# A change to a kernel

A Trainium2 kernel in Tile for eight cores. Each change is traced through the code before it is run; then its result is given, and at the end why.

## The inputs

From the reference program:

~~~python
kernel_name = 'mk_macaron_d1_jaxref_r8_d86179'
~~~

The reference program's inputs, by name, type and shape, before any split over the cores:

~~~text
L0_attn_x: bfloat16 [2, 1024, 128]
L0_attn_W_kv_down: bfloat16 [128, 128]
L0_attn_W_k_up: bfloat16 [128, 128]
L0_attn_W_v_up: bfloat16 [128, 128]
L0_attn_W_q: bfloat16 [128, 128]
L0_attn_W_q_rope: bfloat16 [128, 32]
L0_attn_W_k_rope: bfloat16 [128, 32]
L0_attn_W_o: bfloat16 [128, 128]
L0_ffn_gate_weight: bfloat16 [32, 128]
L0_ffn_gate_up_proj: bfloat16 [32, 192, 128]
L0_ffn_down_proj: bfloat16 [32, 128, 96]
~~~

## The kernel

This version passes the check below.

~~~python
import numpy as np
import ml_dtypes
import concourse.bass as bass
from concourse import mybir
BF = mybir.dt.bfloat16
F = mybir.dt.float32
I32 = mybir.dt.int32
H = mybir.dt.float16
ACT = mybir.ActivationFunctionType
OP = mybir.AluOpType
AX = mybir.AxisListType
GROUPS = [list(range(8))]
P = 128
SCALE = 1.0 / float(np.sqrt(40.0))
BIG = -30000.0
SAFE = 60.0
EPS = 1e-5
def input_shard_spec():
    c = ("core_a", "core_b", "hbm")
    return {"L0_ffn_gate_up_proj": (c, None, None), "L0_ffn_down_proj": (c, None, None)}
def _tables():
    inv = 1.0 / 10000.0 ** (np.arange(0, 32, 2, dtype=np.float32) / 32)
    fr = np.outer(np.arange(1024, dtype=np.float32), inv)
    cos, sin = np.cos(fr), np.sin(fr)
    pcf = np.zeros((8, P, 264), np.float16)
    pcb = np.zeros((8, P, P), np.float32)
    il = np.arange(16)
    for c in range(8):
        t = 8 * np.arange(P) + c
        pcf[c, :, 0:128] = 1.0
        for base in (32, 96):
            for half in (0, 16):
                pcf[c, base + half:base + half + 16, 0:128] = cos[t].T
                pcf[c, base + half:base + half + 16, 128:256] = sin[t].T
        pcf[c, :, 256:264] = (np.arange(8) < c).astype(np.float32)[None, :]
        for base in (0, 64):
            for cp in range(8):
                for r in range(16):
                    pcb[c, base + r, cp * 16 + r] = 1.0
                    if cp > c:
                        pcb[c, base + 16 + r, cp * 16 + r] = 1.0
    cb = np.zeros((P, 276), np.float32)
    cb[:, 0:128] = np.triu(np.ones((P, P)), 1)
    r = np.arange(P)
    for h in range(4):
        cb[:, 128 + h] = np.where((r // 32) % 2 == 1, 1.0, ((r % 32) // 8 == h).astype(np.float32))
    for base in (0, 64):
        for k in range(16):
            cb[base + k, 132:148] = BIG * (k > il)
            cb[base + 16 + k, 132:148] = BIG * (k == il)
    cb[:, 148:276] = np.repeat(cb[:, 128:132], 32, axis=1)
    bf = ml_dtypes.bfloat16
    return pcf, pcb.astype(bf), cb.astype(bf)
class S:
    pass
def ln(nc, wk, x, xn, epst, mhalf):
    st = wk.tile([P, 6], F, name="ln_st")
    mv = wk.tile([P, 2], F, name="ln_mv")
    rs = wk.tile([P, 1], F, name="ln_rs")
    nc.vector.bn_stats(out=st[:], in_=x)
    nc.vector.bn_aggr(out=mv[:], in_=st[:])
    nc.gpsimd.tensor_scalar(out=rs[:], in0=mv[:, 1:2], scalar1=EPS, scalar2=None, op0=OP.add)
    nc.gpsimd.tensor_tensor(out=rs[:], in0=rs[:], in1=mhalf, op=OP.pow)
    nc.vector.tensor_scalar(out=xn, in0=x, scalar1=mv[:, 0:1], scalar2=rs[:], op0=OP.subtract, op1=OP.mult)
def load(tc, s, ins, cp):
    nc = tc.nc
    pcf_h, pcb_h, cb_h = [nc.inline_tensor(a, name=n) for a, n in zip(_tables(), ("t_pcf", "t_pcb", "t_cb"))]
    s.xb = cp.tile([P, 2, P], BF, name="xb")
    s.cb = cp.tile([P, 276], BF, name="cb")
    s.pcf = cp.tile([P, 264], H, name="pcf")
    s.pcb = cp.tile([P, P], BF, name="pcb")
    s.gw = cp.tile([32, P], BF, name="gw")
    s.wg = cp.tile([P, 2, 3, P], BF, name="wg")
    s.dn = cp.tile([P, 4, 96], BF, name="dn")
    s.wd = cp.tile([P, P], BF, name="wd")
    s.up = cp.tile([P, 288], BF, name="up")
    s.wq = cp.tile([P, P], BF, name="wq")
    s.wqr = cp.tile([P, 32], BF, name="wqr")
    s.wop = cp.tile([P, 4, P], BF, name="wop")
    gu = ins["L0_ffn_gate_up_proj"]
    for g in range(2):
        nc.scalar.dma_start(out=s.wg[:, g, :, :], in_=gu[:, g * 96:(g + 1) * 96, :].rearrange("e (kj s) d -> e kj s d", s=3))
    pid = nc.sync.partition_id()
    nc.sync.dma_start(out=s.xb[:], in_=ins["L0_attn_x"].rearrange("b (i c) d -> i b c d", c=8)[:, :, bass.ds(pid, 1), :])
    s.warm = cp.tile([P, 1], F, name="warm")
    s.cf = cp.tile([P, P], F, name="cf")
    nc.vector.memset(s.warm[:], 0.0)
    s.one = cp.tile([P, P], BF, name="one")
    nc.vector.memset(s.one[:], 1.0)
    nc.scalar.activation(out=s.warm[:], in_=s.warm[:], func=ACT.Silu)
    nc.scalar.dma_start(out=s.gw[:], in_=ins["L0_ffn_gate_weight"][:, :])
    nc.scalar.dma_start(out=s.dn[:], in_=ins["L0_ffn_down_proj"].rearrange("e d f -> d e f"))
    nc.sync.dma_start(out=s.wd[:], in_=ins["L0_attn_W_kv_down"][:, :])
    nc.sync.dma_start(out=s.up[:, 0:128], in_=ins["L0_attn_W_k_up"][:, :])
    nc.sync.dma_start(out=s.up[:, 128:256], in_=ins["L0_attn_W_v_up"][:, :])
    nc.sync.dma_start(out=s.up[:, 256:288], in_=ins["L0_attn_W_k_rope"][:, :])
    nc.sync.dma_start(out=s.pcf[:], in_=pcf_h[bass.ds(pid, 1), :, :].rearrange("o p w -> (o p) w"))
    nc.sync.dma_start(out=s.wq[:], in_=ins["L0_attn_W_q"][:, :])
    nc.sync.dma_start(out=s.wqr[:], in_=ins["L0_attn_W_q_rope"][:, :])
    nc.sync.dma_start(out=s.cb[:], in_=cb_h[:, :])
    nc.sync.dma_start(out=s.pcb[:], in_=pcb_h[bass.ds(pid, 1), :, :].rearrange("o p w -> (o p) w"))
    s.mhalf = cp.tile([P, 1], F, name="mhalf")
    nc.gpsimd.memset(s.mhalf[:], -0.5)
    nc.gpsimd.memset(s.cf[:], 1.0)
    nc.gpsimd.affine_select(out=s.cf[:], in_=s.cf[:], pattern=[[-1, P]], base=0, channel_multiplier=1, compare_op=OP.is_equal, fill=0.0)
    s.idt = cp.tile([P, P], BF, name="idt")
    nc.vector.tensor_copy(out=s.idt[:], in_=s.cf[:])
    s.idb = s.idt[:]
    s.onesb = s.one[:]
    s.ub = s.cb[:, 0:128]
    s.mq = s.cb[:, 128:132]
    s.mrhs = s.cb[:, 132:148]
    s.mqx = s.cb[:, 148:276]
def load_late(tc, ins, s):
    wo = ins["L0_attn_W_o"].rearrange("(g h r) d -> h r g d", h=4, r=8)
    for h in range(4):
        tc.nc.sync.dma_start(out=s.wop[h * 32:h * 32 + 8, :, :], in_=wo[h])
def bcast(tc, dst, src, pat, view=None, stream=None):
    with tc.collective(replica_groups=GROUPS, shared_outs=[dst], sems=1, stream=stream) as cc:
        (recv,) = cc.sems
        n = cc.remote_dma_broadcast_einops(dst if view is None else view, src, remote_sem=recv, repeat=pat)
        cc.wait_inc(recv, n, acquire=[dst])
def route_local(nc, s, wk, ps, xnt32, mask, em, rec):
    pl = ps.tile([P, 32], F, tag="misc", name="pl")
    nc.tensor.matmul(pl[:], lhsT=xnt32, rhs=s.gt[:], start=True, stop=True)
    lg = wk.tile([P, 32], F, name="lg")
    m8 = wk.tile([P, 8], F, name="m8")
    rep = wk.tile([P, 32], F, name="rep")
    sm = wk.tile([P, 1], F, name="sm")
    nc.vector.tensor_copy(out=lg[:], in_=pl[:])
    nc.vector.max(out=m8[:], in_=lg[:])
    nc.vector.match_replace(out=rep[:], in_to_replace=m8[:], in_values=lg[:], imm_value=-3.0e38)
    nc.vector.tensor_tensor(out=mask, in0=rep[:], in1=lg[:], op=OP.not_equal)
    nm = wk.tile([P, 1], F, name="nm")
    th = wk.tile([P, 32], F, name="th")
    td = wk.tile([P, 32], F, name="td")
    nc.vector.tensor_scalar(out=nm[:], in0=m8[:, 0:1], scalar1=-0.5, scalar2=None, op0=OP.mult)
    nc.scalar.activation(out=th[:], in_=lg[:], func=ACT.Tanh, scale=0.5, bias=nm[:])
    nc.vector.tensor_scalar(out=td[:], in0=th[:], scalar1=-1.0, scalar2=1.0, op0=OP.mult, op1=OP.add)
    nc.vector.reciprocal(out=td[:], in_=td[:])
    nc.vector.scalar_tensor_tensor(out=td[:], in0=th[:], scalar=1.0, in1=td[:], op0=OP.add, op1=OP.mult)
    nc.vector.scalar_tensor_tensor(out=em, in0=td[:], scalar=1.0, in1=mask, op0=OP.mult, op1=OP.mult, accum_out=sm[:])
    nc.vector.reciprocal(out=rec, in_=sm[:])
    nc.vector.tensor_scalar(out=rec, in0=rec, scalar1=0.5, scalar2=None, op0=OP.mult)
def route_global(nc, s, wk, ps, mall, b, em, wexp):
    pp = ps.tile([P, 32], F, tag="misc", name="pp")
    seq = [(s.lm[:, r, :], mall(r, b)) for r in range(8)]
    if b:
        seq += [(s.onesb, mall(r, 0)) for r in range(8)]
    for k, (a, m) in enumerate(seq):
        nc.tensor.matmul(pp[:], lhsT=a, rhs=m, start=(k == 0), stop=(k == len(seq) - 1))
    wkx = wk.tile([P, 32, 4], H, name="wkx")
    nc.vector.scalar_tensor_tensor(out=wkx[:], in0=pp[:, :, None].to_broadcast([P, 32, 4]), scalar=127.5, in1=em[:, :, None].to_broadcast([P, 32, 4]), op0=OP.is_lt, op1=OP.mult)
    pe = ps.tile([P, P], F, tag="misc", name="pe")
    nc.tensor.matmul(pe[:], lhsT=wkx[:].rearrange("p e k -> p (e k)"), rhs=s.idb, start=True, stop=True)
    nc.scalar.copy(out=wexp, in_=pe[:])
def chunk_w(s, gu, j):
    return s.wt[:].rearrange("p r f -> p (r f)")[:, bass.ds(gu * 24 + j, P, step=48)]
def general(tc, s, outs):
    nc = tc.nc
    with tc.sbuf_pool(name="g_c", bufs=1) as gp, tc.sbuf_pool(name="g_w", bufs=2) as wk, tc.psum_pool(name="g_ps", bufs=2) as ps:
        xt = gp.tile([P, 2, P], F, name="g_x")
        nc.vector.tensor_copy(out=xt[:], in_=s.xb[:])
        def lnt(b, xnt, xnt32=None):
            xn = wk.tile([P, P], F, name="g_xn")
            ln(nc, wk, xt[:, b, :], xn[:], None, s.mhalf[:])
            pt = ps.tile([P, P], F, tag="misc", name="g_pt")
            nc.tensor.transpose(pt[:], xn[:], s.cf[:])
            nc.scalar.copy(out=xnt, in_=pt[:])
            if xnt32 is not None:
                nc.vector.tensor_copy(out=xnt32, in_=pt[:])
        def moe():
            mask = gp.tile([P, 2, 32], BF, name="g_mask")
            mall = gp.tile([P, 8, 2, 32], BF, name="g_mall")
            em = gp.tile([P, 2, 32], F, name="g_em")
            rec = gp.tile([P, 2], F, name="g_rec")
            xnt = gp.tile([P, 2, P], H, name="g_xnt")
            for b in range(2):
                x32 = wk.tile([P, P], F, name="g_x32")
                lnt(b, xnt[:, b, :], x32[:])
                route_local(nc, s, wk, ps, x32[:], mask[:, b, :], em[:, b, :], rec[:, b:b + 1])
            bcast(tc, mall[:], mask[:], "R p b e -> S p R b e")
            for b in range(2):
                wexp = wk.tile([P, P], H, name="g_wexp")
                route_global(nc, s, wk, ps, lambda r, bb: mall[:, r, bb, :], b, em[:, b, :], wexp[:])
                hw = wk.tile([P, 24, P], BF, name="g_hw")
                for j in range(24):
                    pgu = ps.tile([P, 2, P], F, tag="misc", name="g_pgu")
                    for gu in range(2):
                        nc.tensor.matmul(pgu[:, gu, :], lhsT=chunk_w(s, gu, j), rhs=xnt[:, b, :], start=True, stop=True)
                    sg = wk.tile([P, P], BF, name="g_sg")
                    h = wk.tile([P, P], BF, name="g_h")
                    nc.scalar.activation(out=sg[:], in_=pgu[:, 0, :], func=ACT.Silu)
                    nc.vector.tensor_mul(h[:], pgu[:, 1, :], sg[:])
                    nc.vector.tensor_mul(hw[:, j, :], h[:], wexp[:])
                po = ps.tile([P, P], F, tag="misc", name="g_po")
                for j in range(24):
                    nc.tensor.matmul(po[:], lhsT=hw[:, j, :], rhs=chunk_d(s, j), start=(j == 0), stop=(j == 23))
                nc.vector.scalar_tensor_tensor(out=xt[:, b, :], in0=po[:], scalar=rec[:, b:b + 1], in1=xt[:, b, :], op0=OP.mult, op1=OP.add)
        def attn():
            iv = gp.tile([P, 8, P], F, name="g_iv")
            cv = gp.tile([P, 1], F, name="g_cv")
            nc.gpsimd.iota(iv[:], pattern=[[1, 8], [8, P]], base=0, channel_multiplier=-8, allow_small_or_imprecise_dtypes=True)
            nc.vector.reduce_sum(out=cv[:], in_=s.pcf[:, 256:264], axis=AX.X)
            nc.vector.tensor_scalar(out=iv[:], in0=iv[:], scalar1=cv[:], scalar2=-3.0e37, op0=OP.is_gt, op1=OP.mult)
            kl = gp.tile([P, 2, 2, P], H, name="g_kl")
            ql = gp.tile([P, 2, 2, P], H, name="g_ql")
            vl = gp.tile([P, 2, P], H, name="g_vl")
            ka = gp.tile([P, 8, 2, 2, P], H, name="g_ka")
            va = gp.tile([P, 8, 2, P], H, name="g_va")
            for b in range(2):
                xnt = wk.tile([P, P], H, name="g_xa")
                lnt(b, xnt[:])
                for base, dst in ((0, kl), (3, ql)):
                    pk = ps.tile([P, 3, P], F, tag="misc", name="g_pk")
                    for a in range(3):
                        nc.tensor.matmul(pk[:, a, :], lhsT=s.wkq[:, base + a, :], rhs=xnt[:], start=(a == 0), stop=(a == 2), skip_group_check=True)
                    ms = wk.tile([P, P], F, name="g_ms")
                    nk = wk.tile([P, 2, P], F, name="g_nk")
                    nc.vector.tensor_mul(ms[:], pk[:, 2, :], s.pcf[:, 128:256])
                    nc.vector.tensor_mul(nk[:], pk[:, 0:2, :], s.pcf[:, None, 0:128].to_broadcast([P, 2, P]))
                    nc.vector.tensor_add(dst[:, b], nk[:], ms[:, None, :].to_broadcast([P, 2, P]))
                pv = ps.tile([P, P], F, tag="misc", name="g_pv")
                nc.tensor.matmul(pv[:], lhsT=xnt[:], rhs=s.wv[:], start=True, stop=True)
                nc.scalar.copy(out=vl[:, b, :], in_=pv[:])
            bcast(tc, ka[:].rearrange("p r b a t -> p r (b a t)"), kl[:].rearrange("p b a t -> p (b a t)"), "R p f -> S p R f")
            bcast(tc, va[:].rearrange("p r b t -> p r (b t)"), vl[:].rearrange("p b t -> p (b t)"), "R p f -> S p R f")
            for b in range(2):
                at = wk.tile([P, 16, 32], BF, name="g_at")
                nc.vector.memset(at[:], 0.0)
                for h in range(16):
                    g, h4 = h // 4, h % 4
                    a, r0 = g // 2, (g % 2) * 64
                    qh = wk.tile([P, P], H, name="g_qh")
                    nc.vector.tensor_mul(qh[r0:r0 + 64], ql[r0:r0 + 64, b, a, :], s.mq[r0:r0 + 64, h4:h4 + 1].to_broadcast([64, P]))
                    sc = wk.tile([P, 8, P], F, name="g_sc")
                    for c4 in range(2):
                        pq = ps.tile([P, 4, P], F, tag="misc", name="g_pq")
                        nc.tensor.matmul(pq[:], lhsT=qh[r0:r0 + 64], rhs=ka[r0:r0 + 64, c4 * 4:c4 * 4 + 4, b, a, :], start=True, stop=True)
                        nc.vector.tensor_add(sc[:, c4 * 4:c4 * 4 + 4, :], pq[:], iv[:, c4 * 4:c4 * 4 + 4, :])
                    mx = wk.tile([P, 1], F, name="g_mx")
                    nc.vector.tensor_reduce(out=mx[:], in_=sc[:], axis=AX.XY, op=OP.max)
                    nc.vector.tensor_scalar(out=mx[:], in0=mx[:], scalar1=-1.0, scalar2=None, op0=OP.mult)
                    w = wk.tile([P, 8, P], BF, name="g_w")
                    sm = wk.tile([P, 1], F, name="g_sm")
                    nc.scalar.activation(out=w[:], in_=sc[:], func=ACT.Exp, scale=1.0, bias=mx[:], accum_out=sm[:])
                    pw = ps.tile([P, 8, P], BF, tag="misc", name="g_pw")
                    for c in range(8):
                        nc.tensor.transpose(pw[:, c, :], w[:, c, :], s.idb)
                    wt = wk.tile([P, 8, P], BF, name="g_wt")
                    nc.vector.tensor_copy(out=wt[:], in_=pw[:])
                    po = ps.tile([P, 8], F, tag="misc", name="g_pav")
                    for c in range(8):
                        nc.tensor.matmul(po[:], lhsT=wt[:, c, :], rhs=va[:, c, b, h * 8:h * 8 + 8], start=(c == 0), stop=(c == 7))
                    nc.vector.reciprocal(out=sm[:], in_=sm[:])
                    nc.vector.tensor_scalar(out=at[:, h, 0:8], in0=po[:], scalar1=sm[:], scalar2=None, op0=OP.mult)
                pa = ps.tile([P, 4, P], BF, tag="misc", name="g_pa")
                for g in range(4):
                    nc.tensor.transpose(pa[:, g, :], at[:, 4 * g:4 * g + 4, :].rearrange("p a b -> p (a b)"), s.idb)
                att = wk.tile([P, 4, P], BF, name="g_att")
                nc.vector.tensor_copy(out=att[:], in_=pa[:])
                po2 = ps.tile([P, P], F, tag="misc", name="g_po2")
                for g in range(4):
                    nc.tensor.matmul(po2[:], lhsT=att[:, g, :], rhs=s.wop[:, g, :], start=(g == 0), stop=(g == 3))
                nc.vector.tensor_add(xt[:, b, :], xt[:, b, :], po2[:])
        moe()
        attn()
        moe()
        for b in range(2):
            fb = wk.tile([P, P], BF, name="g_fb")
            fa = gp.tile([P, 8, P], BF, name=f"g_fa{b}")
            nc.vector.tensor_copy(out=fb[:], in_=xt[:, b, :])
            bcast(tc, fa[:], fb[:], "R p d -> S p R d")
            nc.sync.dma_start(out=outs[0][b].rearrange("(i c) d -> i c d", c=8), in_=fa[:])
def route_local(nc, s, wk, ps, xnt32, mask, em, rec):
    softmax, fin = route_mask(nc, s, wk, ps, xnt32, mask)
    softmax()
    for _ in fin(em, rec):
        pass
def route_mask(nc, s, wk, ps, xnt32, mask):
    pl = ps.tile([P, 32], F, tag="misc", name="pl")
    nc.tensor.matmul(pl[:], lhsT=xnt32, rhs=s.gt[:], start=True, stop=True)
    m8 = wk.tile([P, 8], F, name="m8")
    lg = wk.tile([P, 32], F, name="lg")
    rep = wk.tile([P, 32], F, name="rep")
    nc.vector.max(out=m8[:], in_=pl[:])
    nc.vector.tensor_copy(out=lg[:], in_=pl[:])
    nc.vector.match_replace(out=rep[:], in_to_replace=m8[:], in_values=lg[:], imm_value=-3.0e38)
    nc.vector.tensor_tensor(out=mask, in0=rep[:], in1=lg[:], op=OP.not_equal)
    nm = wk.tile([P, 1], F, name="nm")
    th = wk.tile([P, 32], F, name="th")
    nc.vector.tensor_scalar(out=nm[:], in0=m8[:, 0:1], scalar1=-0.5, scalar2=None, op0=OP.mult)
    def softmax():
        nc.scalar.activation(out=th[:], in_=lg[:], func=ACT.Tanh, scale=0.5, bias=nm[:])
    def fin(em, rec):
        td = wk.tile([P, 32], F, name="td")
        sm = wk.tile([P, 1], F, name="sm")
        nc.vector.tensor_scalar(out=td[:], in0=th[:], scalar1=-1.0, scalar2=1.0, op0=OP.mult, op1=OP.add)
        yield
        nc.vector.reciprocal(out=td[:], in_=td[:])
        yield
        nc.vector.scalar_tensor_tensor(out=td[:], in0=th[:], scalar=1.0, in1=td[:], op0=OP.add, op1=OP.mult)
        yield
        nc.vector.scalar_tensor_tensor(out=em, in0=td[:], scalar=1.0, in1=mask, op0=OP.mult, op1=OP.mult, accum_out=sm[:])
        yield
        nc.vector.reciprocal(out=rec, in_=sm[:])
        yield
    return softmax, fin
def route_select(nc, s, wk, mall, b):
    ms = wk.tile([P, 8, 32], BF, name="msel")
    nc.vector.tensor_mul(ms[:], mall(slice(0, 8), b), s.ltx[:])
    return ms
def route_count(nc, s, wk, ps, mall, b, em, ms):
    pp = ps.tile([P, 32], F, tag="misc", name="pp")
    seq = [(s.ub, mall(r, b)) for r in range(8)]
    if b:
        seq += [(s.onesb, mall(r, 0)) for r in range(8)]
    seq += [(s.idb, ms[:, r, :]) for r in range(8)]
    for k, (a, m) in enumerate(seq):
        nc.tensor.matmul(pp[:], lhsT=a, rhs=m, start=(k == 0), stop=(k == len(seq) - 1))
    wkx = wk.tile([P, 32, 4], H, name="wkx")
    nc.vector.scalar_tensor_tensor(out=wkx[:], in0=pp[:, :, None].to_broadcast([P, 32, 4]), scalar=127.5, in1=em[:, :, None].to_broadcast([P, 32, 4]), op0=OP.is_lt, op1=OP.mult)
    return wkx
def route_expand(nc, s, ps, wkx, wexp, copy=None):
    pe = ps.tile([P, P], F, tag="misc", name="pe")
    nc.tensor.matmul(pe[:], lhsT=wkx[:].rearrange("p e k -> p (e k)"), rhs=s.idb, start=True, stop=True)
    (copy or nc.scalar.copy)(out=wexp, in_=pe[:])
def route_global(nc, s, wk, ps, mall, b, em, wexp):
    wkx = route_count(nc, s, wk, ps, mall, b, em, route_select(nc, s, wk, mall, b))
    route_expand(nc, s, ps, wkx, wexp)
def chunk_w(s, gu, j):
    return s.wt[j // 8][:].rearrange("p r f -> p (r f)")[:, bass.ds(gu * 8 + j % 8, P, step=16)]
def chunk_d(s, j):
    return s.dt[:, (j % 8) * 3 + j // 8, :]
def rope_k(nc, wk, cs, n, m, out, eng=None):
    ms = wk.tile([P, P], H, name="ms")
    nk = wk.tile([P, 2, P], H, name="nk")
    eng = eng or nc.vector
    eng.tensor_mul(ms[:], m, cs[:, 1, :])
    eng.tensor_mul(nk[:], n, cs[:, 0:1, :].to_broadcast([P, 2, P]))
    for a in range(2):
        eng.tensor_add(out(a), nk[:, a, :].rearrange("p (kb il) -> p kb il", il=16), ms[:].rearrange("p (kb il) -> p kb il", il=16))
def rope_q(nc, wk, cs, n, m, out, eng):
    mq = wk.tile([P, P], H, name="mq")
    nq = wk.tile([P, 2, P], H, name="nq")
    eng.tensor_mul(mq[:], m, cs[:, 1, :])
    eng.tensor_mul(nq[:], n, cs[:, 0:1, :].to_broadcast([P, 2, P]))
    yield
    eng.tensor_add(out, nq[:], mq[:, None, :].to_broadcast([P, 2, P]))
class Attention:
    def __init__(self, nc, tc, s, cp, wk, ps, cc, b, sems):
        self.nc, self.tc, self.s, self.wk, self.ps, self.cc, self.b = nc, tc, s, wk, ps, cc, b
        self.kl = cp.tile([P, 2, P], H, name=f"kl{b}")
        self.vl = cp.tile([P, P], H, name=f"vl{b}")
        self.ql = cp.tile([P, 2, P], H, name=f"ql{b}")
        self.qgat = cp.tile([P, 2, 4, P], H, name=f"qgat{b}")
        self.qblk = None if b else cp.tile([P, 2, 4, P], H, name=f"qblk{b}")
        self.kall = [cp.tile([P, 8, P], H, name=f"kall{b}{a}") for a in range(2)]
        self.vall = cp.tile([P, 8, P], H, name=f"vall{b}")
        self.vaug = cp.tile([P, 8, 16, 32], H, name=f"vaug{b}")
        self.st = cp.tile([P, 4], F, name=f"st{b}")
        self.ns = 1 if b else 3
        self.sall = cp.tile([P, 8, self.ns], F, name=f"sall{b}")
        self.smx = cp.tile([P, self.ns], F, name=f"smx{b}")
        self.sct = cp.tile([P, 1], F, name=f"sct{b}")
        self.sems = sems
        self.tiles = []
        for a in range(2):
            for kbs in ((0,), (1, 7), (2, 6), (3, 5)):
                self.tiles.append([(kb, a) for kb in kbs])
            if a == 0:
                self.tiles.append([(4, 0), (4, 1)])
        self.av = None
        self.live = {}
    def dsts(self):
        return [t[:] for t in (*self.kall, self.vall, self.sall)]
    def kview(self, a):
        return self.kl[:, a, :].rearrange("p (il kb) -> p kb il", kb=8)
    def send_k(self, a):
        gather(self.cc, self.sems[a], self.kall[a][:], self.kl[:, a, :], "R p f -> S p R f")
    def send_v(self):
        gather(self.cc, self.sems[2], self.vall[:], self.vl[:].rearrange_multi_partition("(kb il) d -> kb il d", il=16), "R kb il d -> S R il kb d",
               view=self.vall[:].rearrange_multi_partition("(r il) kb d -> r il kb d", il=16))
    def norms(self, k, eng):
        return self.norm_sums(self.squares(k, eng))
    def squares(self, k, eng):
        src = (self.kl, self.ql)[k]
        sq = self.wk.tile([P, 2, P], BF, name="sq")
        eng.tensor_mul(sq[:], src[:], src[:])
        return sq
    def norm_sums(self, sq):
        nc = self.nc
        pn = self.ps.tile([P, 2, P], F, tag="av" if self.b else "misc", name="pn", bufs=2)
        nc.tensor.matmul(pn[:], lhsT=self.s.onesb, rhs=sq[:], start=True, stop=True)
        return pn
    def largest(self, k, pn):
        k = self.ns if k else 0
        self.nc.vector.tensor_reduce(out=self.st[:, k:k + 1], in_=pn[:], axis=AX.XY, op=OP.max)
    def send_stats(self):
        gather(self.cc, self.sems[3], self.sall[:], self.st[:, 0:self.ns], "R p f -> S p R f")
    def gate_q(self):
        self.nc.vector.tensor_scalar(out=self.ql[:], in0=self.ql[:], scalar1=self.sct[:], scalar2=None, op0=OP.mult)
    def spread_q(self, gated, halves=(0, 1)):
        for a in halves:
            dst = (self.qgat if gated else self.qblk)[:, a].rearrange("p h (x t) -> p h x t", t=32)
            src = self.ql[:, a, :].rearrange("p (x t) -> p x t", t=32)[:, None].to_broadcast([P, 4, 4, 32])
            sel = self.s.mqx.rearrange("p (h t) -> p h t", t=32)[:, :, None, :].to_broadcast([P, 4, 4, 32])
            self.nc.vector.tensor_mul(dst, src, sel)
    def bound(self):
        nc = self.nc
        nc.vector.tensor_reduce(out=self.smx[:], in_=self.sall[:].rearrange("p r f -> p f r"), axis=AX.X, op=OP.max)
        nc.vector.tensor_scalar(out=self.sct[:], in0=self.smx[:, 0:1], scalar1=self.st[:, self.ns:self.ns + 1], scalar2=SAFE * SAFE, op0=OP.mult, op1=OP.is_le)
    def fill_v(self, first=None):
        for half in range(2):
            (self.nc.gpsimd if half or first is None else first).tensor_copy(out=self.vaug[:, 4 * half:4 * half + 4, :, 0:8], in_=self.vall[:, 4 * half:4 * half + 4, :].rearrange("p k (h r) -> p k h r", r=8))
    def scores(self, n, gated=True):
        qb = self.qgat if gated else self.qblk
        nc, s = self.nc, self.s
        sc = self.ps.tile([P, 2, 512], F, tag="sc", name="sc", bufs=2)
        wt = self.wk.tile([P, 2, 512], BF, name="wt", bufs=4)
        lay, off = [], 0
        for kb, a in self.tiles[n]:
            nq = P - 16 * kb
            lay.append((kb, a, off, nq))
            off += 4 * nq
        for k, (kb, a, off, nq) in enumerate(lay):
            for gp in range(2):
                r = slice(64 * gp, 64 * gp + 64)
                o = sc[:, gp, off:off + 4 * nq].rearrange("p (h q) -> p h q", h=4)
                nc.tensor.matmul(o, lhsT=self.kall[a][:].rearrange("p r f -> p (r f)")[r, bass.ds(kb, P, step=8)], rhs=qb[r, a, :, 16 * kb:P], start=(k == 0), stop=False, skip_group_check=True, tile_position=(64 * gp, 0))
        for k, (kb, a, off, nq) in enumerate(lay):
            for gp in range(2):
                r = slice(64 * gp, 64 * gp + 64)
                o = sc[:, gp, off:off + 4 * nq].rearrange("p (h q) -> p h q", h=4)
                nc.tensor.matmul(o[:, :, 0:16], lhsT=s.pcb[r, :], rhs=s.mrhs[r, None, :].to_broadcast([64, 4, 16]), start=False, stop=(k == len(lay) - 1), skip_group_check=True, tile_position=(64 * gp, 0))
        nc.scalar.activation(out=wt[:], in_=sc[:], func=ACT.Exp, scale=1.0 if gated else self.sct[:])
        self.live[n] = (wt, lay)
    def values(self, n):
        nc = self.nc
        wt, lay = self.live.pop(n)
        if self.av is None:
            self.av = self.ps.tile([P, 4, P], F, tag="av", name=f"av{self.b}", bufs=2)
        for k, (kb, a, off, nq) in enumerate(lay):
            for gp in range(2):
                g = 2 * a + gp
                for h in range(4):
                    nc.tensor.matmul(self.av[32 * h:32 * h + 32, g, 16 * kb:P], lhsT=self.vaug[:, kb, 4 * g + h, :], rhs=wt[:, gp, off + h * nq:off + (h + 1) * nq],
                                     start=(n == 0 and k == 0 and gp == 0), stop=(n == len(self.tiles) - 1 and k == len(lay) - 1 and gp == 1), skip_group_check=True, tile_position=(0, 32 * h))
    def turn(self, half):
        nc, s, wk = self.nc, self.s, self.wk
        if half == 0:
            self.t1 = wk.tile([P, 16, 32], F, name="t1")
            self.rc = wk.tile([P, 16], F, name="rc")
            self.at = wk.tile([P, 512], H, name="at")
        b, f = slice(8 * half, 8 * half + 8), slice(256 * half, 256 * half + 256)
        nc.vector.transpose(out=self.t1[:, b].rearrange("p a b -> p (a b)"), in_=self.av[:, 2 * half:2 * half + 2].rearrange("p a b -> p (a b)"))
        nc.vector.reciprocal(out=self.rc[:, b], in_=self.t1[:, b, 8])
        nc.vector.tensor_mul(s.apad[:, b, 0:8], self.t1[:, b, 0:8], self.rc[:, b, None].to_broadcast([P, 8, 8]))
        nc.vector.transpose(out=self.at[:, f], in_=s.apad[:, b].rearrange("p a b -> p (a b)"))
    def project(self, half):
        nc, s = self.nc, self.s
        if half == 0:
            self.pwo = self.ps.tile([P, P], F, tag="misc", name="pwo")
        for g in (2 * half, 2 * half + 1):
            nc.tensor.matmul(self.pwo[:], lhsT=self.at[:, g * P:(g + 1) * P], rhs=s.wop[:, g, :], start=(g == 0), stop=(g == 3))
    def join(self, xin, xout):
        self.nc.vector.tensor_add(xout, self.pwo[:], xin)
class Moe:
    def __init__(self, nc, s, cp, wk, ps, tag):
        self.nc, self.s, self.wk, self.ps = nc, s, wk, ps
        self.h = cp.tile([P, 24, P], H, name="h" + tag)
        self.hw = cp.tile([P, 24, P], H, name="hw" + tag)
        self.wexp = cp.tile([P, P], H, name="wexp" + tag)
        self.em = cp.tile([P, 32], F, name="em" + tag)
        self.rec = cp.tile([P, 1], F, name="rec" + tag)
        self.pend = {}
        self.done = 0
    def hidden(self, q, xnt, act=False, spare=False):
        self.products(q, xnt, spare)
        self.gate(q, act)
    def products(self, q, xnt, spare=False):
        nc = self.nc
        if spare:
            pg = [self.ps.tile([P, 4, P], F, tag="av", name=f"av_gu{k}", bufs=2)[:] for k in range(2)]
        else:
            pg = self.ps.tile([P, 2, 4, P], F, tag="sc", name="sc_gu", bufs=2)
            pg = [pg[:, k] for k in range(2)]
        for gu in range(2):
            for j in range(4):
                nc.tensor.matmul(pg[gu][:, j, :], lhsT=chunk_w(self.s, gu, 4 * q + j), rhs=xnt, start=(j == 0), stop=(j == 3), skip_group_check=True)
        self.pend[q] = pg
    def gate(self, q, act):
        nc, pg = self.nc, self.pend[q]
        if act:
            sg = self.wk.tile([P, 4, P], H, name="sgh")
            uu = self.wk.tile([P, 4, P], H, name="uuh")
            nc.scalar.activation(out=sg[:], in_=pg[0], func=ACT.Silu)
            nc.scalar.copy(out=uu[:], in_=pg[1])
            self.pend[q] = (uu[:], sg[:])
        else:
            sg = self.wk.tile([P, 4, P], F, name="sg")
            nc.scalar.activation(out=sg[:], in_=pg[0], func=ACT.Silu)
            self.pend[q] = (pg[1], sg[:])
    def mul(self, q, pool=False):
        u, sg = self.pend.pop(q)
        (self.nc.gpsimd if pool else self.nc.vector).tensor_mul(self.h[:, 4 * q:4 * q + 4, :], u, sg)
    def weigh(self, q, pool=False):
        (self.nc.gpsimd if pool else self.nc.vector).tensor_mul(self.hw[:, 4 * q:4 * q + 4, :], self.h[:, 4 * q:4 * q + 4, :], self.wexp[:, None, :].to_broadcast([P, 4, P]))
    def down(self, q):
        if self.done == 0:
            self.po = self.ps.tile([P, P], F, tag="misc", name="po")
        for j in range(4 * q, 4 * q + 4):
            self.nc.tensor.matmul(self.po[:], lhsT=self.hw[:, j, :], rhs=chunk_d(self.s, j), start=(self.done == 0), stop=(self.done == 23))
            self.done += 1
    def add(self, xin, xout):
        self.nc.vector.scalar_tensor_tensor(out=xout, in0=self.po[:], scalar=self.rec[:], in1=xin, op0=OP.mult, op1=OP.add)
def gather(cc, sem, dst, src, pat, view=None):
    n = cc.remote_dma_broadcast_einops(dst if view is None else view, src, remote_sem=sem, repeat=pat)
    cc.wait_inc(sem, n, acquire=[dst])
def fast(tc, s, ins, outs, cp, wk, ps):
    nc = tc.nc
    s.apad = cp.tile([P, 16, 32], H, name="apad")
    x1 = cp.tile([P, P], F, name="x1")
    x2 = cp.tile([P, P], F, name="x2")
    fb = [cp.tile([P, P], BF, name=f"fb{b}") for b in range(2)]
    fa = [cp.tile([P, 8, P], BF, name=f"fa{b}") for b in range(2)]
    s.wt = [cp.tile([P, 8, 256], BF, name=f"wt{k}") for k in range(3)]
    wtl = cp.tile([P, 3, 16, 2, 8], BF, name="wtl")
    s.dt = cp.tile([P, 24, P], BF, name="dt")
    dtp = cp.tile([P, 3, P], BF, name="dtp")
    s.gt = cp.tile([P, 32], F, name="gt")
    s.ltx = cp.tile([P, 8, 32], BF, name="ltx")
    s.wkq = cp.tile([P, 6, P], H, name="wkq")
    s.wv = cp.tile([P, P], H, name="wv")
    mask = [cp.tile([P, 32 + k], BF, name=f"mask{k}") for k in range(2)]
    mall = [cp.tile([P, 8, 32 + k], BF, name=f"mall{k}") for k in range(2)]
    m1, m3 = (Moe(nc, s, cp, wk, ps, k) for k in "13")
    at = {}
    ones = float(np.array([0x3C003C00], np.uint32).view(np.float32)[0])
    def stats(x, tag):
        st = wk.tile([P, 6], F, name="ln_st")
        mv = cp.tile([P, 2], F, name="mv_" + tag)
        nc.vector.bn_stats(out=st[:], in_=x)
        nc.vector.bn_aggr(out=mv[:], in_=st[:])
        return mv
    def rstd(mv, tag):
        rs = cp.tile([P, 1], F, name="rs_" + tag)
        ve = cp.tile([P, 1], F, name="ve_" + tag)
        nc.vector.tensor_scalar(out=ve[:], in0=mv[:, 1:2], scalar1=EPS, scalar2=None, op0=OP.add)
        nc.gpsimd.tensor_tensor(out=rs[:], in0=ve[:], in1=s.mhalf[:], op=OP.pow)
        return rs
    def norm(x, mv, rs):
        xn = wk.tile([P, P], F, name="xn")
        nc.vector.tensor_scalar(out=xn[:], in0=x, scalar1=mv[:, 0:1], scalar2=rs[:], op0=OP.subtract, op1=OP.mult)
        return xn
    def flip(xn):
        pt = ps.tile([P, P], F, tag="misc", name="ptx")
        nc.tensor.transpose(pt[:], xn[:], s.cf[:])
        return pt
    def f16(pt, tag, copy):
        xnt = cp.tile([P, P], H, name="xnt_" + tag)
        copy(out=xnt[:], in_=pt[:])
        return xnt
    def f32(pt, tag):
        x32 = cp.tile([P, P], F, name="x32_" + tag)
        nc.vector.tensor_copy(out=x32[:], in_=pt[:])
        return x32
    def emit(b, sem):
        gather(cc, sem, fa[b][:], fb[b][:], "R p d -> S p R d")
        nc.sync.dma_start(out=outs[0][b].rearrange("(i c) d -> i c d", c=8), in_=fa[b][:])
    a1 = Attention(nc, tc, s, cp, wk, ps, None, 1, None)
    a0 = Attention(nc, tc, s, cp, wk, ps, None, 0, None)
    shared = [t[:] for t in (*s.wt, s.dt, *mall, *fa)] + a1.dsts() + a0.dsts()
    with tc.collective(replica_groups=GROUPS, shared_outs=shared, sems=16) as cc, tc.manual_schedule():
        S = list(cc.sems)
        a1.cc = a0.cc = cc
        a1.sems, a0.sems = S[8:12], S[12:16]
        load(tc, s, ins, cp)
        nc.vector.memset(s.apad[:].rearrange("p a b -> p (a b)").bitcast(F), 0.0)
        nc.vector.memset(s.wkq[:, 2, :], 0.0)
        nc.vector.memset(s.wkq[:, 5, :], 0.0)
        nc.gpsimd.memset(a1.vaug[:].rearrange("p a b c -> p (a b c)").bitcast(F), ones)
        def wflip(k, copy):
            pw = ps.tile([P, 2, 16, 8], BF, tag="misc", name="pw")
            for g in range(2):
                nc.tensor.transpose(pw[:, g, :, :].rearrange("p a b -> p (a b)"), s.wg[:, g, k, :], s.idb)
            copy(out=wtl[:, k].rearrange("p e g j -> p g e j"), in_=pw[:])
            gather(cc, S[k], s.wt[k][:], wtl[:, k].rearrange("p e g j -> p (e g j)"), "R p f -> S p R f")
        def keep_warm(n, tag="av"):
            dw = ps.tile([P, 4, P], F, tag=tag, name="dw", bufs=2)
            for k in range(n):
                nc.tensor.matmul(dw[:, 0, :], lhsT=s.onesb, rhs=s.onesb, start=True, stop=True)
        keep_warm(24)
        wflip(0, nc.vector.tensor_copy)
        mva = stats(s.xb[:, 0, :], "a")
        rsa = rstd(mva, "a")
        mvc = stats(s.xb[:, 1, :], "c")
        rsc = rstd(mvc, "c")
        keep_warm(2)
        wflip(1, nc.scalar.copy)
        keep_warm(2)
        wflip(2, nc.scalar.copy)
        wdt = cp.tile([P, P], BF, name="wdt")
        pw = ps.tile([P, P], BF, tag="misc", name="pwd")
        nc.tensor.transpose(pw[:], s.wd[:], s.idb)
        nc.vector.tensor_copy(out=wdt[:], in_=pw[:])
        pg = ps.tile([P, 32], BF, tag="misc", name="pg")
        nc.tensor.transpose(pg[:], s.gw[:], s.idb[0:32, 0:32])
        nc.scalar.copy(out=s.gt[:], in_=pg[:])
        kv = s.wkq[:].rearrange("p a (c r) -> p a c r", r=64)
        def largest_weight(g):
            nc.vector.tensor_reduce(out=a0.st[:, 1 + g:2 + g], in_=wtl[:, :, :, g, :].rearrange("p s e j -> p (s e) j"), axis=AX.XY, op=OP.max, apply_absolute_value=True)
        keep_warm(4)
        pf = ps.tile([P, 288], F, tag="av", name="pf", bufs=2)
        nc.tensor.matmul(pf[:], lhsT=wdt[:], rhs=s.up[:], start=True, stop=True)
        nc.scalar.copy(out=kv[:, 0:2, :, 0:32], in_=pf[:, 0:128].rearrange("p (a c r) -> p a c r", a=2, c=2))
        nc.scalar.copy(out=kv[:, 0:2, :, 32:64], in_=pf[:, None, None, 256:288].to_broadcast([P, 2, 2, 32]))
        nc.scalar.mul(out=kv[:, 2, :, 32:48], in_=pf[:, None, 272:288].to_broadcast([P, 2, 16]), mul=-1.0)
        nc.scalar.copy(out=kv[:, 2, :, 48:64], in_=pf[:, None, 256:272].to_broadcast([P, 2, 16]))
        xa = norm(s.xb[:, 0, :], mva, rsa)
        largest_weight(0)
        pt = flip(xa)
        xnta = f16(pt, "a", nc.scalar.copy)
        x32a = f32(flip(xa), "a")
        nc.scalar.copy(out=s.wv[:], in_=pf[:, 128:256])
        xc = norm(s.xb[:, 1, :], mvc, rsc)
        largest_weight(1)
        keep_warm(4)
        pc = flip(xc)
        xntc = f16(pc, "c", nc.scalar.copy)
        cs = s.pcf[:, 0:256].rearrange("p (k t) -> p k t", k=2)
        smax1, fin1 = route_mask(nc, s, wk, ps, x32a[:], mask[0][:])
        nc.gpsimd.tensor_scalar(out=kv[:, 3:5, :, 0:32], in0=s.wq[:].rearrange("p (a c r) -> p a c r", a=2, c=2), scalar1=SCALE, scalar2=None, op0=OP.mult)
        for a in range(2):
            nc.gpsimd.tensor_scalar(out=kv[:, 3 + a, :, 32:64], in0=s.wqr[:, None, :].to_broadcast([P, 2, 32]), scalar1=SCALE, scalar2=None, op0=OP.mult)
        nc.gpsimd.tensor_scalar(out=kv[:, 5, :, 32:48], in0=s.wqr[:, None, 16:32].to_broadcast([P, 2, 16]), scalar1=-SCALE, scalar2=None, op0=OP.mult)
        nc.gpsimd.tensor_scalar(out=kv[:, 5, :, 48:64], in0=s.wqr[:, None, 0:16].to_broadcast([P, 2, 16]), scalar1=SCALE, scalar2=None, op0=OP.mult)
        gather(cc, S[4], mall[0][:], mask[0][:], "R p e -> S p R e")
        def keys(xnt):
            pk = ps.tile([P, 3, P], F, tag="misc", name="pk")
            for a in range(3):
                nc.tensor.matmul(pk[:, a, :], lhsT=s.wkq[:, a, :], rhs=xnt, start=(a == 0), stop=(a == 2), skip_group_check=True)
            pv = ps.tile([P, P], F, tag="av", name="pv", bufs=2)
            nc.tensor.matmul(pv[:], lhsT=xnt, rhs=s.wv[:], start=True, stop=True)
            return pk, pv
        def queries(xnt):
            pq = ps.tile([P, 3, P], F, tag="misc", name="pq")
            for a in range(3):
                nc.tensor.matmul(pq[:, a, :], lhsT=s.wkq[:, 3 + a, :], rhs=xnt, start=(a == 0), stop=(a == 2), skip_group_check=True)
            return pq
        mall1 = lambda r, _: mall[0][:, r, :]
        m1.hidden(0, xnta[:], act=True)
        pk, pv = keys(xntc[:])
        smax1()
        rope_k(nc, wk, cs, pk[:, 0:2, :], pk[:, 2, :], a1.kview)
        sqk = a1.squares(0, nc.gpsimd)
        nc.gpsimd.tensor_copy(out=s.ltx[:], in_=s.pcf[:, 256:264, None].to_broadcast([P, 8, 32]))
        m1.products(1, xnta[:])
        dnv = s.dn[:].rearrange("p e f -> p (e f)")
        pd = ps.tile([P, 3, P], BF, tag="misc", name="pd")
        for k in range(3):
            nc.tensor.transpose(pd[:, k, :], dnv[:, bass.ds(k, P, step=3)], s.idb)
        nc.scalar.mul(out=dtp[:], in_=pd[:], mul=0.5)
        gather(cc, S[3], s.dt[:], dtp[:].rearrange_multi_partition("(q j) k d -> q j (k d)", j=8), "R q j f -> S R q j f",
               view=s.dt[:].rearrange_multi_partition("(r q) (j k) d -> r q j (k d)", q=16, j=8))
        a1.send_k(0)
        a1.send_k(1)
        m1.gate(1, True)
        f1 = fin1(m1.em[:], m1.rec[:])
        next(f1)
        m1.mul(0)
        for _ in f1:
            pass
        m1.products(2, xnta[:])
        pq = queries(xntc[:])
        pq16 = cp.tile([P, 3, P], H, name="pq16")
        nc.scalar.copy(out=pq16[:], in_=pq[:])
        m1.gate(2, False)
        for _ in rope_q(nc, wk, cs, pq16[:, 0:2, :], pq16[:, 2, :], a1.ql[:], nc.gpsimd):
            pass
        sqq = a1.squares(1, nc.gpsimd)
        pnk = a1.norm_sums(sqk)
        m1.mul(1)
        a1.largest(0, pnk)
        a1.send_stats()
        sel = route_select(nc, s, wk, mall1, 0)
        m1.products(3, xnta[:])
        m1.gate(3, True)
        nc.scalar.copy(out=a1.vl[:], in_=pv[:])
        a1.send_v()
        m1.mul(2)
        wkx = route_count(nc, s, wk, ps, mall1, 0, m1.em[:], sel)
        m1.hidden(4, xnta[:], act=True)
        m1.mul(3)
        route_expand(nc, s, ps, wkx, m1.wexp[:], nc.vector.tensor_copy)
        m1.weigh(1, pool=True)
        m1.weigh(2, pool=True)
        m1.weigh(0)
        m1.products(5, xnta[:])
        m1.gate(5, False)
        pnq = a1.norm_sums(sqq)
        keep_warm(4)
        nc.scalar.activation(out=s.warm[:], in_=s.warm[:], func=ACT.Exp)
        a1.largest(1, pnq)
        a1.bound()
        a1.gate_q()
        a1.spread_q(True)
        m1.weigh(3, pool=True)
        a1.fill_v()
        m1.mul(4)
        m1.down(0)
        m1.down(1)
        a1.scores(0)
        m1.mul(5)
        a1.scores(1)
        m1.weigh(4)
        m1.weigh(5)
        m1.down(2)
        m1.down(3)
        a1.scores(2)
        m1.down(4)
        m1.down(5)
        nc.gpsimd.memset(s.wop[:].rearrange("p a b -> p (a b)").bitcast(F), 0.0)
        load_late(tc, ins, s)
        m1.add(s.xb[:, 0, :], x1[:])
        mvd = stats(x1[:], "d")
        rsd = rstd(mvd, "d")
        nc.gpsimd.memset(a0.vaug[:].rearrange("p a b c -> p (a b c)").bitcast(F), ones)
        a1.scores(3)
        a1.values(0)
        a1.scores(4)
        a1.values(1)
        xd = norm(x1[:], mvd, rsd)
        a1.scores(5)
        pt = flip(xd)
        xntd = f16(pt, "d", nc.vector.tensor_copy)
        a1.values(2)
        pk, pv = keys(xntd[:])
        a1.scores(6)
        pq = queries(xntd[:])
        a1.values(3)
        rope_k(nc, wk, cs, pk[:, 0:2, :], pk[:, 2, :], a0.kview)
        a0.send_k(0)
        sqk = a0.squares(0, nc.vector)
        pn = a0.norm_sums(sqk)
        a1.scores(7)
        q0 = rope_q(nc, wk, cs, pq[:, 0:2, :], pq[:, 2, :], a0.ql[:], nc.vector)
        next(q0)
        a1.values(4)
        a0.largest(0, pn)
        a0.send_stats()
        next(q0, None)
        sqq = a0.squares(1, nc.vector)
        pn = a0.norm_sums(sqq)
        a1.scores(8)
        a1.values(5)
        a0.spread_q(False, (0,))
        a0.largest(1, pn)
        nc.vector.tensor_copy(out=a0.vl[:], in_=pv[:])
        a0.send_v()
        a0.send_k(1)
        a0.bound()
        a0.gate_q()
        a0.spread_q(True)
        a0.fill_v(nc.vector)
        a1.values(6)
        a0.scores(0, gated=False)
        a1.values(7)
        a0.scores(1, gated=False)
        a1.values(8)
        mn = cp.tile([P, 4], F, name="mn")
        fine0 = cp.tile([P, 1], F, name="fine0")
        fine = cp.tile([P, 1], I32, name="fine")
        wsq = cp.tile([P, 2], F, name="wsq")
        ones32 = cp.tile([P, P], F, name="ones32")
        def full(k):
            pc = ps.tile([P, 32], F, tag="misc", name="pc")
            for r in range(8):
                nc.tensor.matmul(pc[:], lhsT=s.onesb, rhs=mall[k][:, r, 0:32], start=(r == 0), stop=(r == 7))
            return pc
        def filled(k):
            nc.vector.tensor_reduce(out=mn[:, k:k + 1], in_=full(k)[:], axis=AX.X, op=OP.min)
        nc.gpsimd.memset(ones32[:], 1.0)
        a1.turn(0)
        a1.turn(1)
        for n in range(9):
            if n < 7:
                a0.scores(n + 2)
            a0.values(n)
            if n < 7:
                keep_warm(1, "misc")
            if n == 2:
                a1.project(0)
                a1.project(1)
                a1.join(s.xb[:, 1, :], fb[1][:])
                emit(1, S[7])
            if n == 3:
                filled(0)
                nc.vector.tensor_mul(wsq[:], a0.smx[:, 1:3], a0.smx[:, 1:3])
            if n == 4:
                pw2 = ps.tile([P, 2], F, tag="misc", name="pw2")
                nc.tensor.matmul(pw2[:], lhsT=ones32[:], rhs=wsq[:], start=True, stop=True)
                nc.vector.tensor_copy(out=wsq[:], in_=pw2[:])
                a0.turn(0)
            if n == 6:
                nc.vector.tensor_scalar(out=mn[:, 3:4], in0=wsq[:, 0:1], scalar1=wsq[:, 1:2], scalar2=(60000.0 / 128.0) ** 2, op0=OP.mult, op1=OP.is_le)
                nc.vector.scalar_tensor_tensor(out=fine0[:], in0=mn[:, 0:1], scalar=127.5, in1=mn[:, 3:4], op0=OP.is_ge, op1=OP.mult)
                nc.vector.tensor_mul(mask[1][:, 32:33], a0.sct[:], a1.sct[:])
        nc.scalar.activation(out=s.warm[:], in_=s.warm[:], func=ACT.Silu)
        a0.turn(1)
        a0.project(0)
        keep_warm(12, "misc")
        a0.project(1)
        a0.join(x1[:], x2[:])
        keep_warm(18, "misc")
        mve = stats(x2[:], "e")
        rse = rstd(mve, "e")
        xe = norm(x2[:], mve, rse)
        pt = flip(xe)
        xnte = f16(pt, "e", nc.scalar.copy)
        x32e = f32(flip(xe), "e")
        mall3 = lambda r, _: mall[1][:, r, 0:32]
        m3.hidden(0, xnte[:], act=True)
        smax3, fin3 = route_mask(nc, s, wk, ps, x32e[:], mask[1][:, 0:32])
        gather(cc, S[5], mall[1][:], mask[1][:], "R p e -> S p R e")
        smax3()
        m3.hidden(1, xnte[:])
        m3.mul(0)
        f3 = fin3(m3.em[:], m3.rec[:])
        m3.hidden(2, xnte[:], act=True, spare=True)
        m3.products(3, xnte[:])
        next(f3)
        next(f3)
        next(f3)
        sel = route_select(nc, s, wk, mall3, 0)
        next(f3)
        m3.mul(1)
        wkx = route_count(nc, s, wk, ps, mall3, 0, m3.em[:], sel)
        m3.gate(3, True)
        m3.mul(2, pool=True)
        route_expand(nc, s, ps, wkx, m3.wexp[:], nc.vector.tensor_copy)
        m3.hidden(4, xnte[:], act=True)
        pc = full(1)
        next(f3)
        m3.weigh(0)
        m3.weigh(1)
        m3.weigh(2, pool=True)
        m3.mul(3)
        m3.hidden(5, xnte[:])
        m3.down(0)
        m3.down(1)
        nc.vector.tensor_reduce(out=mn[:, 2:3], in_=mall[1][:, :, 32:33], axis=AX.XY, op=OP.min)
        nc.vector.tensor_reduce(out=mn[:, 1:2], in_=pc[:], axis=AX.X, op=OP.min)
        m3.weigh(3)
        m3.mul(4)
        m3.down(2)
        m3.down(3)
        m3.mul(5)
        m3.weigh(4)
        m3.down(4)
        m3.weigh(5)
        m3.down(5)
        nc.vector.tensor_mul(mn[:, 2:3], mn[:, 2:3], fine0[:])
        nc.vector.tensor_scalar(out=fine[:], in0=mn[:, 1:2], scalar1=127.5, scalar2=mn[:, 2:3], op0=OP.is_ge, op1=OP.mult)
        m3.add(x2[:], fb[0][:])
        emit(0, S[6])
    return fine
def kernel(tc, ins, outs):
    nc = tc.nc
    with tc.sbuf_pool(name="cp", bufs=1) as cp:
        with tc.sbuf_pool(name="wk", bufs=2) as wk, tc.psum_pool(name="ps", bufs=2) as ps:
            s = S()
            fine = fast(tc, s, ins, outs, cp, wk, ps)
        flag = nc.values_load(fine[0:1, 0:1], min_val=0, max_val=1)
        with tc.If(flag < 1):
            general(tc, s, outs)
~~~

## The check

Each version is built for the chip and then run in the instruction-level simulator with its race detector on. The run must end, and the outputs must be finite and agree with the reference within bounds. A version can fail by a data race, a semaphore race, a deadlock, NaN or inf, wrong values, a read of memory that it has not written, or a refusal by the build. The simulator fills memory that was never written with NaN and refuses most reads of bytes that still belong to an earlier tile. Tile gives a tile its slot at its first write; tiles of one tag take their slots in the order in which the code first writes them, while other ready work may be reordered; a deadlock over slots is found when the kernel is built.

## Change 1, to the kernel above

~~~diff
--- before.py
+++ after.py
@@ -89,7 +89,6 @@
     nc.vector.memset(s.one[:], 1.0)
     nc.scalar.activation(out=s.warm[:], in_=s.warm[:], func=ACT.Silu)
     nc.scalar.dma_start(out=s.gw[:], in_=ins["L0_ffn_gate_weight"][:, :])
-    nc.scalar.dma_start(out=s.dn[:], in_=ins["L0_ffn_down_proj"].rearrange("e d f -> d e f"))
     nc.sync.dma_start(out=s.wd[:], in_=ins["L0_attn_W_kv_down"][:, :])
     nc.sync.dma_start(out=s.up[:, 0:128], in_=ins["L0_attn_W_k_up"][:, :])
     nc.sync.dma_start(out=s.up[:, 128:256], in_=ins["L0_attn_W_v_up"][:, :])
@@ -97,6 +96,7 @@
     nc.sync.dma_start(out=s.pcf[:], in_=pcf_h[bass.ds(pid, 1), :, :].rearrange("o p w -> (o p) w"))
     nc.sync.dma_start(out=s.wq[:], in_=ins["L0_attn_W_q"][:, :])
     nc.sync.dma_start(out=s.wqr[:], in_=ins["L0_attn_W_q_rope"][:, :])
+    nc.sync.dma_start(out=s.dn[:], in_=ins["L0_ffn_down_proj"].rearrange("e d f -> d e f"))
     nc.sync.dma_start(out=s.cb[:], in_=cb_h[:, :])
     nc.sync.dma_start(out=s.pcb[:], in_=pcb_h[bass.ds(pid, 1), :, :].rearrange("o p w -> (o p) w"))
     s.mhalf = cp.tile([P, 1], F, name="mhalf")
@@ -598,8 +598,6 @@
         rsc = rstd(mvc, "c")
         keep_warm(2)
         wflip(1, nc.scalar.copy)
-        keep_warm(2)
-        wflip(2, nc.scalar.copy)
         wdt = cp.tile([P, P], BF, name="wdt")
         pw = ps.tile([P, P], BF, tag="misc", name="pwd")
         nc.tensor.transpose(pw[:], s.wd[:], s.idb)
@@ -622,6 +620,7 @@
         pt = flip(xa)
         xnta = f16(pt, "a", nc.scalar.copy)
         x32a = f32(flip(xa), "a")
+        wflip(2, nc.scalar.copy)
         nc.scalar.copy(out=s.wv[:], in_=pf[:, 128:256])
         xc = norm(s.xb[:, 1, :], mvc, rsc)
         largest_weight(1)
@@ -656,13 +655,6 @@
         sqk = a1.squares(0, nc.gpsimd)
         nc.gpsimd.tensor_copy(out=s.ltx[:], in_=s.pcf[:, 256:264, None].to_broadcast([P, 8, 32]))
         m1.products(1, xnta[:])
-        dnv = s.dn[:].rearrange("p e f -> p (e f)")
-        pd = ps.tile([P, 3, P], BF, tag="misc", name="pd")
-        for k in range(3):
-            nc.tensor.transpose(pd[:, k, :], dnv[:, bass.ds(k, P, step=3)], s.idb)
-        nc.scalar.mul(out=dtp[:], in_=pd[:], mul=0.5)
-        gather(cc, S[3], s.dt[:], dtp[:].rearrange_multi_partition("(q j) k d -> q j (k d)", j=8), "R q j f -> S R q j f",
-               view=s.dt[:].rearrange_multi_partition("(r q) (j k) d -> r q j (k d)", q=16, j=8))
         a1.send_k(0)
         a1.send_k(1)
         m1.gate(1, True)
@@ -674,11 +666,18 @@
         m1.products(2, xnta[:])
         pq = queries(xntc[:])
         pq16 = cp.tile([P, 3, P], H, name="pq16")
+        m1.gate(2, False)
         nc.scalar.copy(out=pq16[:], in_=pq[:])
-        m1.gate(2, False)
         for _ in rope_q(nc, wk, cs, pq16[:, 0:2, :], pq16[:, 2, :], a1.ql[:], nc.gpsimd):
             pass
         sqq = a1.squares(1, nc.gpsimd)
+        dnv = s.dn[:].rearrange("p e f -> p (e f)")
+        pd = ps.tile([P, 3, P], BF, tag="misc", name="pd")
+        for k in range(3):
+            nc.tensor.transpose(pd[:, k, :], dnv[:, bass.ds(k, P, step=3)], s.idb)
+        nc.scalar.mul(out=dtp[:], in_=pd[:], mul=0.5)
+        gather(cc, S[3], s.dt[:], dtp[:].rearrange_multi_partition("(q j) k d -> q j (k d)", j=8), "R q j f -> S R q j f",
+               view=s.dt[:].rearrange_multi_partition("(r q) (j k) d -> r q j (k d)", q=16, j=8))
         pnk = a1.norm_sums(sqk)
         m1.mul(1)
         a1.largest(0, pnk)
@@ -836,17 +835,19 @@
         next(f3)
         m3.mul(1)
         wkx = route_count(nc, s, wk, ps, mall3, 0, m3.em[:], sel)
+        m3.products(4, xnte[:])
         m3.gate(3, True)
         m3.mul(2, pool=True)
         route_expand(nc, s, ps, wkx, m3.wexp[:], nc.vector.tensor_copy)
-        m3.hidden(4, xnte[:], act=True)
+        m3.products(5, xnte[:])
+        m3.gate(4, True)
         pc = full(1)
         next(f3)
         m3.weigh(0)
         m3.weigh(1)
         m3.weigh(2, pool=True)
         m3.mul(3)
-        m3.hidden(5, xnte[:])
+        m3.gate(5, False)
         m3.down(0)
         m3.down(1)
         nc.vector.tensor_reduce(out=mn[:, 2:3], in_=mall[1][:, :, 32:33], axis=AX.XY, op=OP.min)
~~~

### Trace

1. The hunks, in order.
 - `load`: the `s.dn` load leaves the scalar queue and goes on the sync queue after `s.wqr`.
 - `fast`: `keep_warm(2)` (tag "av") and `wflip(2, nc.scalar.copy)` (tag "misc", `wtl[:, 2]`, `S[2]`, `s.wt[2]`) leave the place after `wflip(1)`.
 - `wflip(2)` reappears after `x32a = f32(flip(xa), "a")`.
 - The `pd` transposes, `dtp` and the `S[3]` gather move from after `m1.products(1)` to after `sqq`.
 - `m1.gate(2, False)` goes ahead of the `pq16` copy.
 - In `m3`, `products(4)` moves before `gate(3)`, `products(5)` before `gate(4)`; `gate(5)` keeps its old place.

2. `s.dn` load: same tile, same view; d = 128 partitions, 4 experts, 96 contiguous elements. A plain load may go on the sync queue by the Trainium skill's DMA page. The only reader is the `pd` transposes, still later in the code, so Tile has a write to wait on. Only timing changes.

3. `wflip(2)` writes `copy(out=wtl[:, k]...)` with k = 2. Who reads `wtl`? Two readers: the gather of `wtl[:, k]` inside `wflip`, and `largest_weight(g)`, which reads `wtl[:, :, :, g, :]` with s = 0, 1 and 2. For g = 0 that is 3 x 16 x 8 = 384 elements per partition, of which 128 lie in s = 2.

4. Program order after the change: `wflip(0)`, `wflip(1)`, ..., `xa = norm(...)`, `largest_weight(0)`, `pt = flip(xa)`, `xnta`, `x32a`, `wflip(2)`, `s.wv`, `xc`, `largest_weight(1)`. So is `wtl[:, 2, :, 0, :]` written by anything before `largest_weight(0)`? `wtl = cp.tile([P, 3, 16, 2, 8], BF, name="wtl")` has no memset, and the only writers are the three `wflip` copies. The third comes four statements after the read.

5. Could the schedule put the write first? The block is under `tc.manual_schedule()`, and by Tile's tracking a later write to bytes read earlier is a write-after-read: the scalar copy waits for the vector reduce. The order of the read before the write is thus enforced, on every core. The tile has its slot already, from the copy of `wflip(0)`, so no missing-slot refusal stands in front. `largest_weight(0)` reads 128 never-written bf16 values per partition, filled with NaN. `largest_weight(1)` is after `wflip(2)` and reads only written bytes.

6. What the bytes would feed: `a0.st[:, 1:2]`, then `sall`, `smx[:, 1:2]`, `wsq` and `mn[:, 3:4]`, which decides `fine`. The reduce is the first reader; everything else follows it.

7. PSUM rotation for `wflip(2)`: "misc" has two slots. The order is ptx (`xnta`), ptx (`x32a`), pw, then ptx for `xc`. pw waits until one of the two ptx before it is freed by its copy, and both copies are already queued ahead. No cycle.

8. `pd` move: "misc" order is now pk, pq, pd, then pp. pd needs pk's slot, freed by `rope_k`'s reads, which precede. The scalar order is `gate(2)`, the `pq16` copy, `dtp`; `gate(2)` needs only `products(2)`, which is ahead on TensorE. `s.dt` is first read at `m1.down(0)`, far after the `S[3]` gather. This closes.

9. `m3`, tag "sc", two slots: q0 slot A, q1 slot B, q2 in "av", q3 slot A, q4 slot B, q5 slot A. `products(4)` needs B, last read by `m3.mul(1)`, which stands before it. `products(5)` needs A, last read by `gate(3, True)`'s scalar copies, which also stand before it and wait only on `products(3)` and old SBUF slots. `sgh` for `gate(4)` reuses `gate(2)`'s slot, read by `mul(2)` on gpsimd, already queued. The `mul(2)` operands are SBUF copies, legal for gpsimd. "misc": pp, pe, pc, po unchanged in order. No fault here.

10. Weighing: the slot moves close; the single fault is `largest_weight(0)` reading the third plane of `wtl` before its only writer. It is certain on every schedule and comes early. The forecast is a read of memory never written.

Verdict before the run: it reads memory that it has not written, or goes out of bounds (chance of passing: 4 in 100).

### Result

The version read memory that it had not written, or went out of bounds.

~~~text
concourse.bass_interp.WorkerFailure: Worker process crashed during simulation: 1 (exit code 1), 3 (exit code 1), 4 (exit code 1), 6 (exit code 1), 7 (exit code 1), 8 (exit code 1)
Worker 1 raised RuntimeError: Attempt to read data for sbuf tensor wtl_113 (id: 16) accessed memory that's partially uninitialized
(The other workers' errors are in this exception's `raised`, and on stderr.)
~~~

## Trying a fix

Steps 3 to 5 found this fault. The tile `wtl_113` in worker 1's message is `wtl`; "partially uninitialized" fits the 128 unwritten values among the 384 that `largest_weight(0)` reads before the moved `wflip(2, nc.scalar.copy)`.

~~~diff
--- before.py
+++ after.py
@@ -617,5 +617,4 @@
         nc.scalar.copy(out=kv[:, 2, :, 48:64], in_=pf[:, None, 256:272].to_broadcast([P, 2, 16]))
         xa = norm(s.xb[:, 0, :], mva, rsa)
-        largest_weight(0)
         pt = flip(xa)
         xnta = f16(pt, "a", nc.scalar.copy)
@@ -624,4 +623,5 @@
         nc.scalar.copy(out=s.wv[:], in_=pf[:, 128:256])
         xc = norm(s.xb[:, 1, :], mvc, rsc)
+        largest_weight(0)
         largest_weight(1)
         keep_warm(4)
~~~

Both reductions now follow all three copies into `wtl`, so every plane is written and Tile has a write to wait on. Their columns of `a0.st` are first sent much later, and the vector engine's wait on the third copy closes no cycle, since that copy needs only earlier work. The remaining risk is a fault in the moved `pd` block or the earlier `m3` products that the crash hid; their slot orders close in the trace. Chance of passing: 90 in 100.

The patched version passed the check.

The run confirms that the fault is gone and that no second one stood behind it in the check; it was not run on a chip. The patch cures the fault and keeps every move of the change. It gives up the early place of `largest_weight(0)`, which now follows `xc = norm(...)`.

## Why change 1 failed

The rule comes from the check and the code: a vector reduce's read needs a writer earlier in the code for every byte, and Tile's tracking places a later writer behind that read. In the passing kernel all three `wflip` calls stood before both reduces, which protected them.

A chip would meet the fault too (not run): the maximum in `a0.st[:, 1:2]` would include leftover SBUF bytes, and it goes into `mn[:, 3:4]` and so into `fine`. `sall` holds every core's value, so all cores compute the same wrong bound: it can send all of them into `general` or hide a bound that is exceeded.

The trace in hindsight. The forecast was right. Steps 3 to 5 decided it: the plane s = 2 of `wtl`, its single writer, and the write-after-read that keeps the writer behind the reduce.

Step 9 is false in "last read by `gate(3, True)`'s scalar copies": one of the two reads is the `ACT.Silu` activation into `sg`, the other `nc.scalar.copy` into `uu`. Its ordering conclusion stands.

The slot orders of steps 7 to 9 are borne out by the build, which a deadlock over slots would have stopped before the simulation, and by the patched version, which keeps those moves.

To carry over. When a producer called once per plane is moved later, list every reader of the tile, reductions over all planes included, and check that every plane a reader covers is still written before it.
